# A change to a kernel

A Trainium2 kernel in raw Bass. Each change is traced through the code before it is run; then its result is given, and at the end why.

## The inputs

From the reference program:

~~~python
kernel_name = 'mk_adj_ffn_d2_adj_r2_d947f9'
~~~

The reference program's inputs, by name, type and shape:

~~~text
x: float32 [128, 128, 128]
adj: int32 [128, 128, 128]
L0_gnn_W: float32 [128, 128]
L0_gnn_a_1: float32 [128, 1]
L0_gnn_a_2: float32 [128, 1]
L0_gnn_a_12: float32 [128, 128]
L0_gnn_W_1: float32 [128, 128]
L0_gnn_W_2: float32 [128, 128]
L0_ffn_W_gat: float32 [128, 16]
L0_ffn_att_src: float32 [4, 4]
L0_ffn_att_dst: float32 [4, 4]
L0_ffn_b_gat: float32 [16]
L0_ffn_ln_gamma: float32 [16]
L0_ffn_ln_beta: float32 [16]
L0_ffn_W1: float32 [4, 128, 256]
L0_ffn_b1: float32 [4, 256]
L0_ffn_W2: float32 [4, 256, 128]
L0_ffn_b2: float32 [4, 128]
L0_ffn_edge_index: int32 [2, 524288]
L1_gnn_Wqkv: float32 [384, 128]
L1_gnn_bqkv: float32 [384]
L1_gnn_Wo: float32 [128, 128]
L1_gnn_bo: float32 [128]
L1_gnn_ln1_g: float32 [128]
L1_gnn_ln1_b: float32 [128]
L1_gnn_W1: float32 [512, 128]
L1_gnn_b1: float32 [512]
L1_gnn_W2: float32 [128, 512]
L1_gnn_b2: float32 [128]
L1_gnn_ln2_g: float32 [128]
L1_gnn_ln2_b: float32 [128]
L1_ffn_Wr: float32 [128, 8]
L1_ffn_W1s: float32 [128, 512]
L1_ffn_b1s: float32 [512]
L1_ffn_W2s: float32 [512, 128]
L1_ffn_b2s: float32 [128]
L1_ffn_W1p: float32 [8, 128, 512]
L1_ffn_b1p: float32 [8, 512]
L1_ffn_W2p: float32 [8, 512, 128]
L1_ffn_b2p: float32 [8, 128]
~~~

## The kernel

This version passes the check below. Parts that the changes do not touch are left out, as marked.

~~~python
from contextlib import ExitStack
import numpy as np
import concourse.bass as bass
from concourse import mybir
from concourse.alu_op_type import AluOpType as ALU
ACT = mybir.ActivationFunctionType
AX = mybir.AxisListType.X
F32 = mybir.dt.float32
BF16 = mybir.dt.bfloat16
I32 = mybir.dt.int32
U32 = mybir.dt.uint32
P = 128
Q = 4
T = Q * P
GT = 9
GE = GT * P
ST = 8
NINTH = 16
RING = 12
H0, E0 = 4, 4
VW = H0 * (1 + E0)
PW = H0 + VW
H1 = 8
HD = P // H1
E1 = 8
FC = 4
EPS = 1e-5
NEG = 9e15
FAR = 1e30
HI, LO = 16, 8
CT = 64
SKIP = float(2**23)
PER = (100, 177)
class Steps:
    def __init__(self, sem, names):
        self.sem, self.names, self.n = sem, {s: k + 1 for k, s in enumerate(names)}, len(names)
        assert len(self.names) == len(names)
    def at(self, i, name):
        return (i + 1) * self.n + self.names[name]
class Chain:
    def __init__(self, sem, per):
        self.sem, self.per, self.n, self.i = sem, per, 0, 0
    def turn(self, i):
        self.i, self.n = i, 0
    def count(self, ins):
        self.n += 1
        ins.then_inc(self.sem, 1)
    def wait(self, eng):
        eng.wait_ge(self.sem, self.i * self.per + self.n)
    def end(self):
        assert self.n == self.per, (self.n, self.per)
def program(nc, a, NB, NE):
    NCH = NB // Q
    M = NB * P
    CE = NE // P // NCH
    SG = CE // ST
    assert SG * ST == CE and SG % 2 == 0
    FR = P * P * 4
    FILLS = 2 * -(-(NE + (NB + 8) * GE) // (2 * FR))
    CAP = FILLS * FR
    TURNS = (NE // GE + NB + 3) // 2
    FILLED = 16 * FILLS // 2
    sorted_edges = nc.dram_tensor("sorted_edges", (CAP, 2), U32, kind="Internal").ap()
    node_rows = nc.dram_tensor("node_rows", (M, PW), F32, kind="Internal").ap()
    expert_rows = nc.dram_tensor("expert_rows", (M, E0, P), F32, kind="Internal").ap()
    with ExitStack() as ctx:
        def sb(name, shape, dt=F32):
            return ctx.enter_context(nc.sbuf_tensor(name, shape, dt))
        def psum(name, shape, dt=F32):
            return ctx.enter_context(nc.psum_tensor(name, shape, dt))
        def sem(name):
            return ctx.enter_context(nc.semaphore(name))
        X = sb("X", [P, NB, P])
        pay = sb("pay", [P, NB, PW])
        dnf = sb("dn", [P, max(NB * H0, T)])
        dn = dnf[:, 0:NB * H0].rearrange("p (b h) -> p b h", h=H0)
        mixT = dnf[0:E1 + 1, 0:T]
        dm3 = sb("dm3", [P, NB, 3, 2 * H0], BF16)
        Og = sb("Og", [P, 2, GT, P], BF16)
        ring = sb("ring", [P, RING, GT, PW])
        ringf = ring[:, :, :, :].rearrange("p r k f -> p (r k f)")
        place = {"f_W1": ringf[:, 0:1024].rearrange("p (e f m) -> p e f m", e=E0, f=2),
                 "f_W2": ringf[:, 1024:2048].rearrange("p (e f m) -> p e f m", e=E0, f=2),
                 "g_W": ringf[:, 2048:2176], "g_a12": ringf[:, 2176:2304], "g_W1": ringf[:, 2304:2432],
                 "g_W2": ringf[:, 2432:2560],
                 "f_b2": Og[:, :, :, :].bitcast(F32).rearrange("p o k e -> p (o k e)")[0:1, 0:E0 * P]}
        w = {}
        wl = []
        for name, shape in (
            ("g_W", [P, P]), ("g_a12", [P, P]), ("g_W1", [P, P]), ("g_W2", [P, P]), ("g_a1", [P, 1]), ("g_a2", [P, 1]),
            ("f_Wgat", [P, H0 * E0]), ("f_asrc", [P, H0 * E0]), ("f_adst", [P, H0 * E0]), ("f_bgat", [P, H0 * E0]),
            ("f_gam", [P, H0 * E0]), ("f_bet", [P, H0 * E0]),
            ("f_W1", [P, E0, 2, P]), ("f_b1", [P, E0, 2]), ("f_W2", [P, E0, 2, P]), ("f_b2", [1, E0 * P]),
            ("a_Wqkv", [P, 3 * P]), ("a_bqk", [P, 2]), ("a_bv", [1, P]), ("a_Wo", [P, P]), ("a_bo", [1, P]),
            ("a_g1", [P, P]), ("a_b1", [P, P]), ("a_g2", [P, P]), ("a_b2", [P, P]),
# ... lines 96 to 98 left out
        ):
            w[name] = place.get(name)
            if w[name] is None:
                w[name] = sb(name, shape)[tuple(slice(None) for _ in shape)]
            wl.append((w[name], a[name]))
        ident = sb("ident", [P, P])
        identb = sb("identb", [P, P], BF16)
        iota = sb("iota", [P, P], BF16)
        before = sb("before", [P, P], BF16)
# ... lines 108 to 111 left out
        ones1 = sb("ones1", [1, P])
        headmask = sb("headmask", [P, H1])
        lower = sb("lower", [P, E1, E1])
        adjc = sb("adjc", [P, Q, P], I32)
        words = sb("words", [P, max(4 * CE, GT * P // 2)])
        assert CE == P
        srcc, dstc, tmpi = (words[:, k * CE:(k + 1) * CE].bitcast(I32) for k in range(3))
        far = words[:, 3 * CE:4 * CE]
        dhi = sb("dhi", [P, CE], BF16)
        rec = sb("rec", [P, CE, 2], U32)
        pos = sb("pos", [P, ST])
        idx = sb("idx", [P, 2, ST], U32)
        recs = sb("recs", [P, 2, ST, 2], U32)
        neg = sb("neg", [P, Q, P])
        negf = neg[:, :, :].rearrange("p q j -> p (q j)")
        starts, tot, toti = negf[:, 0:NB + 1], negf[:, P + 1:P + 1 + NB], negf[:, 2 * P + 1:2 * P + 3 + NB].bitcast(I32)
        gstart = sb("gstart", [1, NB + 2], I32)
        bst = sb("bst", [P, Q, 6])
        mv = sb("mv", [P, Q, 2])
# ... lines 131 to 146 left out
        big2 = sb("big2", [P, 8, P])
        big3 = sb("big3", [P, 8, P])
        stage = sb("stage", [P, 2, 1, GT, PW])
        gidx = sb("gidx", [P, 2, 1, GT, 2], U32)
        ring_dst = sb("ring_dst", [P, RING, GT, 2], U32)
        OT = words[:, :].bitcast(BF16)[:, 0:GT * P].rearrange("p (k e) -> p k e", k=GT)
        zg = sb("zg", [P, GT, H0])
        eg = sb("eg", [P, GT, H0])
        Vg = sb("Vg", [P, GT, VW])
        V3 = sb("V3", [P, GT, 3, VW], BF16)
        agg = sb("agg", [P, Q, VW])
        xTb = sb("xTb", [P, T])
        mix0 = sb("mix0", [P, Q, E0])
        mixw = sb("mixw", [P, Q, E1 + 1])
        ffh = [t[:, 4 * h:4 * h + 4, :].rearrange("p a b -> p (a b)") for t in (big1, big2) for h in range(2)]
        gates = sb("gates", [P, Q, E1])
        pairs = big1[:, 0:4, :].rearrange("p a (b c) -> p (a b) c", c=E1)
        cmp1 = pairs[:, 0:Q * E1, :].rearrange("p (q a) c -> p q a c", q=Q)
        cmp2 = pairs[:, Q * E1:2 * Q * E1, :].rearrange("p (q a) c -> p q a c", q=Q)
# ... lines 166 to 170 left out
        rows_b = yb[:, :, :, :].bitcast(BF16).rearrange("p q e f -> p (q e f)")
        hi1 = rows_b[:, 0:2 * CT * HI].rearrange("p (o n) -> p o n", o=2)
        lo1 = rows_b[:, 2 * CT * HI:2 * CT * (HI + LO)].rearrange("p (o n) -> p o n", o=2)
        O = hid1[:, 2:4, :].bitcast(BF16).rearrange("p o (k b) -> p o k b", k=ST)
        pR = psum("pR", [P, 8, P])
        pS = psum("pS", [P, 8, P])
        p4 = psum("p4", [P, T])
        p4b = p4[:, :].bitcast(BF16).rearrange("p (k e) -> p k e", e=P)
        p5 = psum("p5", [P, T])
        p5b = p5[:, T - P // 2:T].bitcast(BF16)
        p6 = psum("p6", [P, T])
        p7 = psum("p7", [P, T])
        weights_in = sem("weights_in")
        edges_in = sem("edges_in")
        x_in = sem("x_in")
        consts = sem("consts")
        counted_onehot = sem("counted_onehot")
        counted = sem("counted")
        bases_ready = sem("bases_ready")
# ... lines 190 to 200 left out
        chaing = sem("chaing")
# ... lines 202 to 205 left out
        ring_out = sem("ring_out")
        ring_filled = sem("ring_filled")
        ring_freed = sem("ring_freed")
        y_in = sem("y_in")
        adj_in = sem("adj_in")
        result_out = sem("result_out")
        vwork = {0: ["xn"], 5: ["masked"], 6: ["prob"], 9: ["zmin"], 10: ["x1"], 11: ["xn1"], 13: ["pay"]}
        twork = {1: ["xT"], 2: ["hT"], 3: ["gT", "ay"], 4: ["logits"], 7: ["PT", "hpT"], 8: ["hout"], 12: ["xT1", "hrow"]}
        for e in range(E0):
            twork[12 + e] = twork.get(12 + e, []) + [f"up0_{e}", f"up1_{e}", f"down{e}"]
        ahead = lambda name, g: [f"{name}{g + 1}"] if g + 1 < SG else []
        V1 = Steps(sem("vector_1"), ["onehot0"] + [s for g in range(SG) for s in [f"prod{g}", f"idx{g}"] + ahead("onehot", g) + vwork.get(g, [])])
        T1 = Steps(sem("tensor_1"), ["rank0"] + [s for g in range(SG) for s in [f"ranked{g}"] + ahead("rank", g) + twork.get(g, [])])
        A1 = Steps(sem("scalar_1"), ["xT", "hT", "gT", "ay", "exp", "PT", "hpT", "elu", "xT1"]
                   + [f"{s}{e}" for e in range(E0) for s in ("gelu0_", "gelu1_", "y")])
        VG = Steps(sem("vector_g"), ["z", "next_onehot", "parts"])
        TG = Steps(sem("tensor_g"), ["dstscore", "next_T", "sums"])
        AG = Steps(sem("scalar_g"), ["exp", "next_T"])
        qs = range(Q)
        order = list(range(1, E1 + 1)) + [0]
        V2 = Steps(sem("vector_2"), ["agg", "mask", "gexp0", "allowed", "x2", "xn", "keys0", "add0", "max0", "keys1"]
                   + [s for q in qs for s in ([f"add{q + 1}", f"max{q + 1}"] if q < Q - 1 else [])
                      + ([f"keys{q + 2}"] if q < Q - 2 else []) + [f"ctx{q}"]] + ["y1", "xn3", "gexp", "gate"])
        T2 = Steps(sem("tensor_2"), ["maskT", "xT", "qT", "kT", "v", "scores0"]
                   + [s for q in qs for s in ([f"scores{q + 1}"] if q < Q - 1 else []) + [f"PT{q}", f"ctx{q}"]]
                   + ["ctxT", "attn", "y1T"] + [f"ffup{f}" for f in range(FC)] + ["ff", "xT3", "router", "mixT"])
        A2 = Steps(sem("scalar_2"), ["gate0", "xT", "qT", "kT", "v"]
                   + [f"{s}{q}" for q in qs for s in ("exp", "PT")]
                   + ["ctxT", "y1T"] + [f"relu{f}" for f in range(FC)] + ["xT3", "rexp", "mixT"])
        VB = Steps(sem("vector_b"), [f"mix{e}" for e in order])
        TB = Steps(sem("tensor_b"), [f"{s}{e}" for e in order for s in ("up0_", "up1_", "up2_", "up3_", "down")])
        AB = Steps(sem("scalar_b"), [f"gelu{f}_{e}" for e in order for f in range(FC)])
        block = ctx.enter_context(nc.Block())
        sorted_tiles = sorted_edges[0:CAP // GE * GE, :].rearrange("(g p k) w -> p g k w", p=P, k=GT)
        CH1, CH2 = PER
        @block.sync
        def _(sp):
            def wait(sm_, value):
                sp.wait_ge(sm_, value)
                sp.sem_inc(passed, 1)
# ... lines 246 to 250 left out
            def load_chunk(c):
                sp.dma_start(adjc[:, :, :], a["adj"].rearrange("b i j -> i b j")[:, bass.ds(c * Q, Q), :]).then_inc(chunk_in, 16)
                sp.dma_start(srcc, e_view[0][:, bass.ds(c * CE, CE)]).then_inc(chunk_in, 16)
                sp.dma_start(dstc, e_view[1][:, bass.ds(c * CE, CE)]).then_inc(chunk_in, 16)
            sp.wait_ge(bases_ready, 1)
            sp.dma_start(X[:, :, :], a["x"].rearrange("b n f -> n b f")).then_inc(x_in, 16)
# ... lines 257 to 273 left out
            def load_idx(it, h):
                sp.dma_start(gidx[:, h, :, :, :], sorted_tiles[:, bass.ds(it * 2 + h, 1), :, :]).then_inc(gidx_in[h], 16)
# ... lines 276 to 278 left out
            with sp.Fori(0, turns) as it:
                for h in range(2):
                    slot = (it % (RING // 2)) * 2 + h
                    wait(gathered[h], 16 * GT * (it + 1))
                    wait(ring_freed, it * 2 + h + 1)
                    sp.dma_start(ring[:, bass.ds(slot, 1), :, :], stage[:, h, :, :, :]).then_inc(ring_out, 16)
# ... lines 285 to 292 left out
        def _(pool):
# ... lines 294 to 317 left out
            pool.wait_ge(consts, 15)
            pool.tensor_copy(identb[:, :], ident[:, :]).then_inc(consts, 1)
            pool.affine_select(out=headmask[:, :], in_=headmask[:, :], compare_op=ALU.is_ge, fill=0.0, base=HD - 1,
                               pattern=[[HD, H1]], channel_multiplier=-1).then_inc(consts, 1)
# ... lines 322 to 336 left out
            pool.wait_ge(V1.sem, V1.at(NCH - 1, "pay"))
            pool.partition_all_reduce(gmall[:, :], gmx[:, :], P, bass.bass_isa.ReduceOp.max).then_inc(guard_ready, 1)
            turns = pool.value_load(gstart[0:1, NB + 1:NB + 2], min_val=1, max_val=TURNS)
            with pool.Fori(0, turns) as it:
# ... lines 341 to 349 left out
        def _(act):
            act.wait_ge(weights_in, 16 * len(wl))
            act.wait_ge(consts, 17)
            act.activation(sm[:, 15:16], zero[:, 0:1], ACT.Copy).then_inc(A1.sem, A1.n)
            def copy(steps, i, name, dst, src, *waits):
                for st, what in waits:
                    act.wait_ge(st.sem, st.at(i, what))
                act.activation(dst, src, ACT.Copy).then_inc(steps.sem, 1)
            with act.Fori(0, NCH) as c:
                copy(A1, c, "xT", xT[:, :], p4[:, :], (T1, "xT"))
# ... lines 360 to 365 left out
                copy(A1, c, "PT", bufD[:, :], p4[:, :], (T1, "PT"))
                copy(A1, c, "hpT", bufB[:, :], p5[:, :], (T1, "hpT"))
                act.wait_ge(V1.sem, V1.at(c, "zmin"))
                act.activation(bufC[:, :], bufC[:, :], ACT.Exp).then_inc(A1.sem, 1)
                copy(A1, c, "xT1", xT[:, :], p5[:, :], (T1, "xT1"))
                for e in range(E0):
                    for f in range(2):
                        act.wait_ge(T1.sem, T1.at(c, f"up{f}_{e}"))
                        act.activation(hid[:, f, :], pS[:, 4 * f:4 * f + 4, :], ACT.Gelu,
                                       bias=w["f_b1"][:, e, f:f + 1]).then_inc(A1.sem, 1)
                    act.wait_ge(T1.sem, T1.at(c, f"down{e}"))
                    if e == 0:
                        act.wait_ge(stores_done, c + 1)
                    act.activation(yb[:, :, e, :], p7[:, :].rearrange("p (q f) -> p q f", q=Q), ACT.Copy).then_inc(A1.sem, 1)
            act.wait_ge(stores_done, NCH + 1)
            act.wait_ge(chunk_in, 48 * (NCH + 1))
            act.activation(sm[:, 15:16], zero[:, 0:1], ACT.Copy).then_inc(A2.sem, A2.n)
            act.wait_ge(tables_ready, 1)
            act.activation(dn, dn, ACT.Exp).then_inc(guard_ready, 1)
            act.activation(sm[:, 14:15], zero[:, 0:1], ACT.Copy).then_inc(AB.sem, AB.n)
            def transposed_rows():
                act.activation(OT[:, 0:8, :], p4b, ACT.Copy)
                return act.activation(OT[:, 8, :], p5b, ACT.Copy)
            act.wait_ge(TG.sem, TG.at(-1, "next_T"))
            transposed_rows().then_inc(AG.sem, AG.n)
            def load_y(c):
                act.dma_start(yb[:, :, :, :], expert_rows.rearrange("(b n) e f -> n b e f", n=P)[:, bass.ds(c * Q, Q), :, :]).then_inc(y_in, 16)
            def load_adj(c):
                act.dma_start(adjc[:, :, :], a["adj"].rearrange("b i j -> i b j")[:, bass.ds(c * Q, Q), :]).then_inc(adj_in, 16)
            load_y(0)
            load_adj(0)
            def back(c, s):
                e = order[s]
                for f in range(FC):
                    act.wait_ge(TB.sem, TB.at(c, f"up{f}_{e}"))
                    act.activation(hid1[:, f, :], pR[:, 4 * (f % 2):4 * (f % 2) + 4, :], ACT.Gelu,
                                   bias=w["m_b1"][:, e, f:f + 1]).then_inc(AB.sem, 1)
            def store(c):
                act.wait_ge(VB.sem, VB.at(c, "mix0"))
                act.dma_start(a["out"].rearrange("b n f -> n b f")[:, bass.ds(c * Q, Q), :],
                              X[:, bass.ds(c * Q, Q), :]).then_inc(result_out, 16)
            def front(c, behind):
                for q in qs:
                    g0 = act.value_load(gstart[0:1, bass.ds(c * Q + q, 1)], min_val=0, max_val=CAP // GE)
                    g1 = act.value_load(gstart[0:1, bass.ds(c * Q + q + 1, 1)], min_val=1, max_val=CAP // GE)
                    with act.Fori(g0, g1) as g:
                        act.wait_ge(VG.sem, VG.at(g, "z"))
                        act.activation(eg[:, :, :], zg[:, :, :], ACT.Exp).then_inc(AG.sem, 1)
                        act.wait_ge(TG.sem, TG.at(g, "next_T"))
                        transposed_rows().then_inc(AG.sem, 1)
                behind(0)
                act.wait_ge(V2.sem, V2.at(c, "mask"))
                load_adj((c + 1) % NCH)
                act.wait_ge(V2.sem, V2.at(c, "gexp0"))
                act.activation(small2[:, 0:Q * E0], small[:, 0:Q * E0], ACT.Exp).then_inc(A2.sem, 1)
                behind(1)
                behind(2)
                act.wait_ge(V2.sem, V2.at(c, "x2"))
                load_y((c + 1) % NCH)
                copy(A2, c, "xT", xT[:, :], p4[:, :], (T2, "xT"))
                act.wait_ge(T2.sem, T2.at(c, "qT"))
                act.activation(bufA[:, :], p5[:, :], ACT.Identity, bias=w["a_bqk"][:, 0:1]).then_inc(A2.sem, 1)
                act.wait_ge(T2.sem, T2.at(c, "kT"))
                act.activation(bufB[:, :], p4[:, :], ACT.Identity, bias=w["a_bqk"][:, 1:2]).then_inc(A2.sem, 1)
                act.wait_ge(T2.sem, T2.at(c, "v"))
                act.activation(vext[:, :, :, 0:HD].rearrange("p q h d -> p (q h) d"),
                               p5[:, :].rearrange("p (q d) -> p q d", d=HD), ACT.Copy).then_inc(A2.sem, 1)
                behind(3)
                for q in qs:
                    act.wait_ge(V2.sem, V2.at(c, f"max{q}"))
                    act.activation(big2[:, :, :], big2[:, :, :], ACT.Exp, scale=HD ** -0.5).then_inc(A2.sem, 1)
                    if q < 2:
                        behind(4 + q)
                    act.wait_ge(T2.sem, T2.at(c, f"PT{q}"))
                    act.activation(big3[:, 0:4, :], p4[:, :].rearrange("p (h i) -> p h i", h=4), ACT.Copy)
                    act.activation(big3[:, 4:8, :], p6[:, :].rearrange("p (h i) -> p h i", h=4), ACT.Copy).then_inc(A2.sem, 1)
                copy(A2, c, "ctxT", bufA[:, :], p4[:, :], (T2, "ctxT"))
                behind(6)
# ... lines 444 to 464 left out
        def _(pe):
# ... lines 466 to 468 left out
            with pe.Fori(0, NE // P // CT // 2) as i:
                for o in range(2):
# ... lines 471 to 474 left out
                    m.then_inc(counted, 1)
            pe.wait_ge(counted_onehot, NE // P // CT + 1)
            for h in range(2):
                m = pe.matmul(pS[:, 4 * h:4 * h + 4, :], big3[:, 0, :], big1[:, 4 * h:4 * h + 4, :], start=True, stop=True)
# ... lines 479 to 484 left out
            def rank(c, g):
                pe.wait_ge(V1.sem, V1.at(c, f"onehot{g}"))
                for h in range(2):
                    m = pe.matmul(pR[:, 4 * h:4 * h + 4, 0:NB], before[:, :], O[:, g % 2, 4 * h:4 * h + 4, 0:NB],
                                  start=False, stop=False, skip_group_check=True)
                m.then_inc(T1.sem, 1)
            def ranked(c, g):
                pe.wait_ge(V1.sem, V1.at(c, f"prod{g}"))
                for h in range(2):
                    m = pe.matmul(pR[:, 4 * h:4 * h + 4, 0:NB], notbefore[:, :], O[:, g % 2, 4 * h:4 * h + 4, 0:NB],
                                  start=False, stop=False, skip_group_check=True)
                m.then_inc(T1.sem, 1)
            def turn(dst, src, inc, who=ident):
                for q in qs:
                    m = pe.transpose(dst[:, q * P:(q + 1) * P], src[:, q * P:(q + 1) * P], ident[:, :])
                m.then_inc(inc.sem, 1)
            def flat(t):
                return t[:, :, :].rearrange("p q f -> p (q f)")
            def rows_bias(dst, q, bias, start=False):
                return pe.matmul(dst[:, q * P:(q + 1) * P], ones1[:, :], bias, start=start, stop=True)
            def slices(c):
                def s_xT():
                    pe.wait_ge(V1.sem, V1.at(c, "xn"))
                    turn(p4, flat(xn), T1)
                def s_hT():
                    pe.wait_ge(A1.sem, A1.at(c, "xT"))
                    pe.matmul(p5[:, :], w["g_W"][:, :], xT[:, :], start=True, stop=True).then_inc(T1.sem, 1)
                def s_gT():
                    pe.wait_ge(A1.sem, A1.at(c, "hT"))
                    pe.matmul(p4[:, :], w["g_a12"][:, :], bufA[:, :], start=True, stop=True).then_inc(T1.sem, 1)
                    for q in qs:
                        m = pe.matmul(p6[:, q:q + 1], bufA[:, q * P:(q + 1) * P], w["g_a2"][:, :], start=True, stop=True)
                    m.then_inc(T1.sem, 1)
                def s_logits():
                    pe.wait_ge(A1.sem, A1.at(c, "gT"))
                    for q in qs:
                        m = pe.matmul(p5[:, q * P:(q + 1) * P], bufB[:, q * P:(q + 1) * P], bufA[:, q * P:(q + 1) * P],
                                      start=True, stop=True)
                    m.then_inc(T1.sem, 1)
                def s_PT():
                    pe.wait_ge(V1.sem, V1.at(c, "prob"))
                    turn(p4, bufC, T1)
                    pe.wait_ge(A1.sem, A1.at(c, "PT"))
                    for q in qs:
                        m = pe.matmul(p5[:, q * P:(q + 1) * P], xn[:, q, :], bufD[:, q * P:(q + 1) * P], start=True, stop=True)
                    m.then_inc(T1.sem, 1)
                def s_hout():
                    pe.wait_ge(A1.sem, A1.at(c, "hpT"))
                    for q in qs:
                        pe.matmul(p4[:, q * P:(q + 1) * P], xT[:, q * P:(q + 1) * P], w["g_W1"][:, :], start=True, stop=False)
                        m = pe.matmul(p4[:, q * P:(q + 1) * P], bufB[:, q * P:(q + 1) * P], w["g_W2"][:, :], start=False, stop=True)
                    m.then_inc(T1.sem, 1)
                def s_hrow():
                    pe.wait_ge(V1.sem, V1.at(c, "xn1"))
                    turn(p5, flat(xn), T1)
                    pe.wait_ge(A1.sem, A1.at(c, "xT1"))
                    for q in qs:
                        m = pe.matmul(p6[:, q * 16:(q + 1) * 16], xT[:, q * P:(q + 1) * P], w["f_Wgat"][:, :], start=True, stop=True)
                    m.then_inc(T1.sem, 1)
                def s_expert(e):
                    for f in range(2):
                        if e > 0:
                            pe.wait_ge(A1.sem, A1.at(c, f"gelu{f}_{e - 1}"))
                        pe.matmul(pS[:, 4 * f:4 * f + 4, :], w["f_W1"][:, e, f, :], xT[:, :], start=True, stop=True).then_inc(T1.sem, 1)
                    for f in range(2):
                        pe.wait_ge(A1.sem, A1.at(c, f"gelu{f}_{e}"))
                    if e > 0:
                        pe.wait_ge(A1.sem, A1.at(c, f"y{e - 1}"))
                    for q in qs:
                        for f in range(2):
                            pe.matmul(p7[:, q * P:(q + 1) * P], hid[:, f, q * P:(q + 1) * P], w["f_W2"][:, e, f, :],
                                      start=(f == 0), stop=False)
                        m = rows_bias(p7, q, w["f_b2"][0:1, e * P:(e + 1) * P])
                    m.then_inc(T1.sem, 1)
                return {1: [s_xT], 2: [s_hT], 3: [s_gT], 4: [s_logits], 7: [s_PT], 8: [s_hout],
                        12: [s_hrow, lambda: s_expert(0)]} | {12 + e: [lambda e=e: s_expert(e)] for e in range(1, E0)}
            with pe.Fori(0, NCH) as c:
# ... lines 562 to 565 left out
                    if g + 1 < SG:
                        rank(c, g + 1)
                    for slice_ in work.get(g, []):
                        slice_()
            pe.wait_ge(A1.sem, A1.at(NCH - 1, f"y{E0 - 1}"))
            for steps in (T2, TB):
                pe.matmul(p7[:, 0:P], ident[:, :], ident[:, :], start=True, stop=True).then_inc(steps.sem, steps.n)
            def transposed_rows(g):
                for k in range(GT):
                    m = pe.transpose(p4b[:, k, :] if k < 8 else p5b, og(g)[:, k, :], identb[:, :])
                return m
            def og(g):
                return Og[:, bass.ds(g % 2, 1), :, :].rearrange("p o k e -> p (o k) e")
            pe.wait_ge(VG.sem, VG.at(-1, "next_onehot"))
            transposed_rows(0).then_inc(TG.sem, TG.n)
            def up(c, s):
                e = order[s]
                for f in range(FC):
                    if f >= 2:
                        pe.wait_ge(AB.sem, AB.at(c, f"gelu{f - 2}_{e}"))
                    elif s > 0:
                        pe.wait_ge(AB.sem, AB.at(c, f"gelu{f + 2}_{order[s - 1]}"))
                    pe.matmul(pR[:, 4 * (f % 2):4 * (f % 2) + 4, :], w["m_W1"][:, e, f, :], xTb[:, :], start=True, stop=True).then_inc(TB.sem, 1)
# ... lines 589 to 602 left out
            def front(c, up, down):
                pe.wait_ge(A2.sem, A2.at(c - 1, "mixT"))
                for q in qs:
                    pe.matmul(p6[:, q * 3 * VW:(q + 1) * 3 * VW], onesb[:, :], zerob[:, 0:3 * VW], start=True, stop=False, skip_group_check=True)
                    g0 = pe.value_load(gstart[0:1, bass.ds(c * Q + q, 1)], min_val=0, max_val=CAP // GE)
                    g1 = pe.value_load(gstart[0:1, bass.ds(c * Q + q + 1, 1)], min_val=1, max_val=CAP // GE)
                    with pe.Fori(g0, g1) as g:
                        pe.wait_ge(AG.sem, AG.at(g - 1, "next_T"))
                        for k in range(GT):
                            for part in range(3):
                                m = pe.matmul(p5[:, k * 8:(k + 1) * 8], OT[:, k, :],
                                              dm3[:, bass.ds(c * Q + q, 1), part, :].rearrange("p o f -> p (o f)"),
                                              start=(part == 0), stop=(part == 2))
                        m.then_inc(TG.sem, 1)
                        pe.wait_ge(VG.sem, VG.at(g, "next_onehot"))
                        transposed_rows(g + 1).then_inc(TG.sem, 1)
                        pe.wait_ge(VG.sem, VG.at(g, "parts"))
                        for k in range(GT):
                            m = pe.matmul(p6[:, q * 3 * VW:(q + 1) * 3 * VW], og(g)[:, k, :],
                                          V3[:, k, :, :].rearrange("p s f -> p (s f)"), start=False, stop=False,
                                          skip_group_check=True)
                        m.then_inc(TG.sem, 1)
                pe.wait_ge(V2.sem, V2.at(c, "mask"))
                turn(p6, bufC, T2)
# ... lines 627 to 630 left out
                up(2)
                pe.wait_ge(AG.sem, AG.at(g1 - 1, "next_T"))
                pe.sem_inc(passed, 1)
                pe.wait_ge(V2.sem, V2.at(c, "xn"))
                turn(p4, flat(xn), T2)
                down(2)
                pe.wait_ge(A2.sem, A2.at(c, "xT"))
                pe.matmul(p5[:, :], w["a_Wqkv"][:, 0:P], xT[:, :], start=True, stop=True).then_inc(T2.sem, 1)
                pe.matmul(p4[:, :], w["a_Wqkv"][:, P:2 * P], xT[:, :], start=True, stop=True).then_inc(T2.sem, 1)
                pe.wait_ge(A2.sem, A2.at(c, "qT"))
# ... lines 641 to 645 left out
                def scores(q):
                    pe.wait_ge(V2.sem, V2.at(c, f"keys{q}"))
                    if q > 0:
                        pe.wait_ge(V2.sem, V2.at(c, f"add{q - 1}"))
                    for h in range(2):
                        m = pe.matmul(pS[:, 4 * h:4 * h + 4, :], bufA[:, q * P:(q + 1) * P], big1[:, 4 * h:4 * h + 4, :],
                                      start=True, stop=True)
                    m.then_inc(T2.sem, 1)
                scores(0)
                down(3)
                for q in qs:
                    if q < Q - 1:
                        scores(q + 1)
                    if q < 2:
                        up(4 + q)
                    pe.wait_ge(A2.sem, A2.at(c, f"exp{q}"))
                    for h in range(H1):
                        m = pe.transpose((p4, p6)[h // 4][:, h % 4 * P:(h % 4 + 1) * P], big2[:, h, :], ident[:, :])
# ... lines 664 to 684 left out
                for f in range(FC):
                    if f >= 2:
                        pe.wait_ge(A2.sem, A2.at(c, f"relu{f - 2}"))
                    pe.matmul(pS[:, 4 * (f % 2):4 * (f % 2) + 4, :], w["a_W1"][:, f, :], xT[:, :], start=True, stop=True).then_inc(T2.sem, 1)
                for f in range(FC):
                    pe.wait_ge(A2.sem, A2.at(c, f"relu{f}"))
# ... lines 691 to 718 left out
        def _(vec):
            def cols(t):
                return t[:, :].rearrange("p (q f) -> p q f", q=Q)
# ... lines 722 to 724 left out
            def do(chain, ins, bare=False):
                chain.count(ins)
                chain.wait(vec)
                if bare:
                    vec.sem_inc(passed, 1)
            def sig(steps, i, name, ins, bare=False):
                ins.then_inc(steps.sem, 1)
                vec.wait_ge(steps.sem, steps.at(i, name))
                if bare:
                    vec.sem_inc(passed, 1)
            NT = NE // P
# ... lines 736 to 750 left out
            vec.wait_ge(counted, 2 + NT // CT)
            do(setup, vec.tensor_copy(small[:, 0:ST * LO], p7[:, 0:ST * LO]))
            vec.tensor_tensor(big1[:, :, :].rearrange("p k (a b) -> p k a b", a=HI),
                              ident[:, :].rearrange("p (k a) -> p k a", k=ST).unsqueeze(3).broadcast_to([P, ST, HI, LO]),
# ... lines 755 to 757 left out
            cnt = yb[:, :, :, :].rearrange("p q e f -> p (q e) f")[:, 0:ST, 0:NB]
            do(setup, vec.tensor_copy(cnt, pS[:, :, 0:NB]))
            do(setup, vec.tensor_reduce(tot, cnt.rearrange("p k b -> p b k"), AX, ALU.add))
            do(setup, vec.tensor_scalar(toti[:, 0:NB], tot, float(GE - 1), None, op0=ALU.add))
            do(setup, vec.tensor_single_scalar(toti[:, 0:NB], toti[:, 0:NB], 7, op=ALU.arith_shift_right))
            do(setup, vec.tensor_scalar(toti[:, 0:NB], toti[:, 0:NB], float(-(-2**16 // GT)), None, op0=ALU.mult))
            do(setup, vec.tensor_single_scalar(toti[:, 0:NB], toti[:, 0:NB], NINTH, op=ALU.arith_shift_right))
            do(setup, vec.tensor_copy(tot, toti[:, 0:NB]))
            do(setup, vec.tensor_scalar(tot, tot, 1.0, None, op0=ALU.max))
            do(setup, vec.memset(starts[:, 0:1], 0.0))
            do(setup, vec.tensor_tensor_scan(starts[:, 1:NB + 1], tot, zero[:, 0:NB], 0.0, ALU.add, ALU.add))
            do(setup, vec.tensor_copy(gstart[0:1, 0:NB + 1], starts[0:1, :]))
            do(setup, vec.tensor_scalar(toti[0:1, 0:1], starts[0:1, NB:NB + 1], 2.0, None, op0=ALU.add))
            do(setup, vec.tensor_single_scalar(gstart[0:1, NB + 1:NB + 2], toti[0:1, 0:1], 1, op=ALU.arith_shift_right))
            do(setup, vec.tensor_scalar(big1[:, 0, 0:NB], starts[:, 0:NB], float(GE), None, op0=ALU.mult))
            for k in range(1, ST):
                do(setup, vec.tensor_tensor(big1[:, k, 0:NB], big1[:, k - 1, 0:NB], cnt[:, k - 1, :], ALU.add))
            do(setup, vec.memset(gmx[:, :], -3e38))
            vec.memset(sm[:, 12:13], 0.0).then_inc(V1.sem, V1.n)
            vec.memset(sm[:, 13:14], 0.0).then_inc(bases_ready, 1)
            def inv_sqrt(chain, var, n=Q):
                v, y, t = nb_[:, 0:n, 0], nb_[:, 0:n, 1], nb_[:, 0:n, 2]
                do(chain, vec.tensor_scalar(v, var, EPS, None, op0=ALU.add))
                do(chain, vec.tensor_single_scalar(nbi[:, 0:n], nb_[:, 0:n, 0].bitcast(I32), 1, op=ALU.arith_shift_right))
                do(chain, vec.tensor_scalar(y.bitcast(I32), nbi[:, 0:n], -1.0, float(0x5F3759DF), op0=ALU.mult, op1=ALU.add))
                for r in range(3):
                    do(chain, vec.tensor_tensor(t, y, y, ALU.mult))
                    do(chain, vec.scalar_tensor_tensor(t, t, -0.5, v, ALU.mult, ALU.mult))
                    do(chain, vec.scalar_tensor_tensor(y if r < 2 else rstd[:, 0:n], t, 1.5, y, ALU.add, ALU.mult))
            def norm(chain, src, dst, last=None):
                for q in qs:
                    chain.count(vec.bn_stats(bst[:, q, :], src(q)))
# ... lines 790 to 803 left out
            def over(t, n):
                return t.unsqueeze(2)
            def stage1(c):
                xq = lambda q: X[:, bass.ds(c * Q + q, 1), :].rearrange("p o f -> p (o f)")
                xc = X[:, bass.ds(c * Q, Q), :]
                def w_xn():
                    vec.sem_inc(passed, 1)
                    norm(c1, xq, lambda q: xn[:, q, :], (V1, c, "xn"))
                def w_masked():
                    vec.wait_ge(T1.sem, T1.at(c, "logits"))
                    vec.wait_ge(A1.sem, A1.at(c, "ay"))
                    do(c1, vec.tensor_tensor(cols(bufC), cols(p5), sm[:, 0:Q].unsqueeze(2).broadcast_to([P, Q, P]), ALU.add))
                    do(c1, vec.scalar_tensor_tensor(bufC[:, :], bufC[:, :], 0.2, bufC[:, :], ALU.mult, ALU.max))
                    do(c1, vec.tensor_scalar(cols(bufD), adjc[:, :, :], 0.0, None, op0=ALU.is_gt))
                    do(c1, vec.tensor_tensor(bufC[:, :], bufC[:, :], bufD[:, :], ALU.mult))
                    do(c1, vec.tensor_scalar(bufD[:, :], bufD[:, :], NEG, -NEG, op0=ALU.mult, op1=ALU.add))
                    do(c1, vec.tensor_tensor(bufC[:, :], bufC[:, :], bufD[:, :], ALU.add))
                    do(c1, vec.tensor_reduce(sm[:, 4:8], cols(bufC), AX, ALU.max))
                    sig(V1, c, "masked", vec.tensor_tensor(cols(bufC), cols(bufC), sm[:, 4:8].unsqueeze(2).broadcast_to([P, Q, P]), ALU.subtract))
                def w_prob():
                    vec.wait_ge(A1.sem, A1.at(c, "exp"))
                    do(c1, vec.tensor_reduce(sm[:, 4:8], cols(bufC), AX, ALU.add))
                    do(c1, vec.reciprocal(sm[:, 8:12], sm[:, 4:8]))
                    sig(V1, c, "prob", vec.tensor_tensor(cols(bufC), cols(bufC), sm[:, 8:12].unsqueeze(2).broadcast_to([P, Q, P]), ALU.mult))
                def w_zmin():
                    vec.wait_ge(T1.sem, T1.at(c, "hout"))
                    sig(V1, c, "zmin", vec.tensor_scalar(bufC[:, :], p4[:, :], 0.0, None, op0=ALU.min))
                def w_x1():
                    vec.wait_ge(A1.sem, A1.at(c, "elu"))
                    do(c1, vec.scalar_tensor_tensor(bufC[:, :], p4[:, :], 0.0, bufC[:, :], ALU.max, ALU.add))
                    sig(V1, c, "x1", vec.scalar_tensor_tensor(xc, cols(bufC), -1.0, xc, ALU.add, ALU.add))
                def w_xn1():
                    vec.sem_inc(passed, 1)
                    norm(c1, xq, lambda q: xn[:, q, :], (V1, c, "xn1"))
# ... lines 838 to 863 left out
                def onehot(g):
                    prev = T1.at(c, f"ranked{g - 2}") if g >= 2 else T1.at(c - 1, f"ranked{SG - 2 + g}")
                    vec.wait_ge(T1.sem, prev)
                    sig(V1, c, f"onehot{g}", vec.tensor_tensor(
                        O[:, g % 2, :, 0:NB], iota[:, 0:NB].unsqueeze(1).broadcast_to([P, ST, NB]),
                        dhi[:, g * ST:(g + 1) * ST].unsqueeze(2).broadcast_to([P, ST, NB]), ALU.is_equal))
# ... lines 870 to 887 left out
            do(cm, vec.tensor_tensor(guard, dn, gmall[:, :].unsqueeze(1).broadcast_to([P, NB, H0]), ALU.add))
            do(cm, vec.scalar_tensor_tensor(guard, guard, 0.2, guard, ALU.mult, ALU.max))
            do(cm, vec.tensor_scalar(guard, guard, -1.0, None, op0=ALU.mult))
            do(cm, vec.tensor_tensor(dn, dn, pay[:, :, 0:H0], ALU.add))
            do(cm, vec.scalar_tensor_tensor(dn, dn, 0.2, dn, ALU.mult, ALU.max))
            vec.tensor_tensor(dn, dn, guard, ALU.add).then_inc(tables_ready, 1)
            vec.wait_ge(tables_ready, 1)
# ... lines 895 to 898 left out
            vec.wait_ge(guard_ready, 2)
            weighted = pay[:, :, H0:PW].rearrange("p b (h f) -> p b h f", h=H0)
            do(cm, vec.tensor_tensor(weighted, weighted, dn.unsqueeze(3).broadcast_to([P, NB, H0, 1 + E0]), ALU.mult))
            do(cm, vec.memset(mixw[:, :, :], 1.0))
            for k, steps in enumerate((V2, VB)):
                vec.memset(sm[:, 12 + k:13 + k], 0.0).then_inc(steps.sem, steps.n)
            vec.memset(small2[:, 0:1], 0.0).then_inc(ring_freed, RING)
            def onehot_rows(g):
                dst = ring_dst[:, bass.ds(g % RING, 1), :, :].rearrange("p o k w -> p (o k) w").bitcast(F32)[:, :, 1:2]
                return vec.tensor_tensor(Og[:, bass.ds(g % 2, 1), :, :].rearrange("p o k e -> p (o k) e"),
                                         iota[:, :].unsqueeze(1).broadcast_to([P, GT, P]), dst.broadcast_to([P, GT, P]), ALU.is_equal)
            vec.wait_ge(ring_filled, 1)
            onehot_rows(0).then_inc(VG.sem, VG.n)
            def top2(v, n, sel):
                a, b = cmp1[:, :, 0:n, 0:n], cmp2[:, :, 0:n, 0:n]
                other, own = v.unsqueeze(2).broadcast_to([P, Q, n, n]), v.unsqueeze(3).broadcast_to([P, Q, n, n])
                do(c2, vec.tensor_tensor(a, other, own, ALU.is_gt))
                do(c2, vec.tensor_tensor(b, other, own, ALU.is_equal))
                do(c2, vec.tensor_tensor(b, b, lower[:, 0:n, 0:n].unsqueeze(1).broadcast_to([P, Q, n, n]), ALU.mult))
                do(c2, vec.tensor_tensor(a, a, b, ALU.add))
                do(c2, vec.tensor_reduce(sel, a, AX, ALU.add))
                do(c2, vec.tensor_scalar(sel, sel, 1.5, None, op0=ALU.is_lt))
            def per_q(t):
                return t.unsqueeze(2)
            def back(c, s):
                cb.turn(c)
# ... lines 925 to 929 left out
                if e == 0:
                    sig(VB, c, "mix0", vec.tensor_tensor(xc, cols(p7), xc, ALU.add))
                    return
                for q in qs:
                    m = vec.scalar_tensor_tensor(xq(q), p7[:, q * P:(q + 1) * P], mixw[:, q, e:e + 1], xq(q), ALU.mult, ALU.add)
                    if q < Q - 1:
                        cb.count(m)
                    else:
                        sig(VB, c, f"mix{e}", m)
            def front(c, behind):
# ... lines 940 to 942 left out
                for q in qs:
                    g0 = vec.value_load(gstart[0:1, bass.ds(c * Q + q, 1)], min_val=0, max_val=CAP // GE)
                    g1 = vec.value_load(gstart[0:1, bass.ds(c * Q + q + 1, 1)], min_val=1, max_val=CAP // GE)
                    with vec.Fori(g0, g1) as g:
                        cg.turn(g)
                        rows = ring[:, bass.ds(g % RING, 1), :, :].rearrange("p o k f -> p (o k) f")
                        vec.wait_ge(TG.sem, TG.at(g, "dstscore"))
                        d8 = p5[:, 0:GT * 8].rearrange("p (k f) -> p k f", k=GT)
                        do(cg, vec.tensor_tensor(zg[:, :, :], rows[:, :, 0:H0], d8[:, :, 0:H0], ALU.add))
                        do(cg, vec.scalar_tensor_tensor(zg[:, :, :], zg[:, :, :], 0.2, zg[:, :, :], ALU.mult, ALU.max))
                        sig(VG, g, "z", vec.tensor_tensor(zg[:, :, :], zg[:, :, :], d8[:, :, H0:2 * H0], ALU.add))
                        vec.wait_ge(ring_filled, g + 2)
                        vec.wait_ge(TG.sem, TG.at(g - 1, "sums"))
                        onehot_rows(g + 1).then_inc(VG.sem, 1)
                        vec.wait_ge(AG.sem, AG.at(g, "exp"))
                        vec.tensor_tensor(Vg[:, :, :].rearrange("p k (h f) -> p k h f", h=H0),
                                          rows[:, :, H0:PW].rearrange("p k (h f) -> p k h f", h=H0),
                                          eg[:, :, :].unsqueeze(3).broadcast_to([P, GT, H0, 1 + E0]), ALU.mult).then_inc(ring_freed, 1)
                        vec.wait_ge(ring_freed, g + RING + 1)
                        do(cg, vec.tensor_copy(V3[:, :, 0, :], Vg[:, :, :]))
                        do(cg, vec.tensor_tensor(Vg[:, :, :], Vg[:, :, :], V3[:, :, 0, :], ALU.subtract))
                        do(cg, vec.tensor_copy(V3[:, :, 1, :], Vg[:, :, :]))
                        vec.tensor_tensor(V3[:, :, 2, :], Vg[:, :, :], V3[:, :, 1, :], ALU.subtract).then_inc(VG.sem, 1)
                        cg.end()
                vec.wait_ge(TG.sem, TG.at(g1 - 1, "sums"))
                sig(V2, c, "agg", vec.tensor_reduce(agg[:, :, :], p6[:, 0:Q * 3 * VW].rearrange("p (q s f) -> p q f s", q=Q, s=3), AX, ALU.add))
                do(c2, vec.tensor_tensor(agg[:, :, :], agg[:, :, :], pay[:, bass.ds(c * Q, Q), H0:PW], ALU.add))
                vec.wait_ge(adj_in, 16 * (c + 1))
                sig(V2, c, "mask", vec.tensor_scalar(cols(bufC), adjc[:, :, :], 0.0, None, op0=ALU.is_gt))
                a5 = agg[:, :, :].rearrange("p q (h f) -> p q h f", h=H0)
                s3 = small[:, :].rearrange("p (q h) -> p q h", q=Q)
                t3 = small2[:, :].rearrange("p (q h) -> p q h", q=Q)
                s4 = small[:, :].rearrange("p (q h e) -> p q h e", q=Q, h=H0)
                den = sm[:, 0:16].rearrange("p (q h) -> p q h", q=Q)
                do(c2, vec.tensor_scalar(den, a5[:, :, :, 0], 1e-16, None, op0=ALU.add))
                do(c2, vec.reciprocal(den, den))
                do(c2, vec.tensor_tensor(s4, a5[:, :, :, 1:1 + E0], den.unsqueeze(3).broadcast_to([P, Q, H0, E0]), ALU.mult))
# ... lines 980 to 1020 left out
                def keys(q):
                    sig(V2, c, f"keys{q}", vec.tensor_tensor(big1[:, :, :], bufB[:, q * P:(q + 1) * P].unsqueeze(1).broadcast_to([P, H1, P]),
                                                            headmask[:, :].unsqueeze(2).broadcast_to([P, H1, P]), ALU.mult))
# ... lines 1024 to 1026 left out
                def shifted(q):
                    vec.wait_ge(T2.sem, T2.at(c, f"scores{q}"))
                    if q > 0:
                        vec.wait_ge(T2.sem, T2.at(c, f"PT{q - 1}"))
                    sig(V2, c, f"add{q}", vec.tensor_tensor(big2[:, :, :], pS[:, :, :], neg[:, q:q + 1, :].broadcast_to([P, H1, P]), ALU.add))
                    do(c2, vec.tensor_reduce(mxh[:, :], big2[:, :, :], AX, ALU.max))
                    sig(V2, c, f"max{q}", vec.tensor_tensor(big2[:, :, :], big2[:, :, :], mxh[:, :].unsqueeze(2).broadcast_to([P, H1, P]), ALU.subtract))
# ... lines 1034 to 1084 left out
_OUT = ((128, 128, 128), "float32")
# ... lines 1086 to 1113 left out
def kernel(**inputs):
    import concourse.bacc as bacc
    from concourse.bass_utils import run_bass_kernel_spmd
    nc = bacc.Bacc("TRN2", target_bir_lowering=False, num_devices=1)
    arrays, aps = {}, {}
    for name, v in laid_out(inputs).items():
        arrays[f"in_{name}"] = v
        aps[name] = nc.dram_tensor(f"in_{name}", v.shape, mybir.dt.from_np(v.dtype), kind="ExternalInput").ap()
    aps["out"] = nc.dram_tensor("out_x", _OUT[0], F32, kind="ExternalOutput").ap()
    program(nc, aps, NB=arrays["in_x"].shape[0], NE=arrays["in_edges"].shape[1])
    r = run_bass_kernel_spmd(nc, [arrays], core_ids=[0])
    return r.results[0]["out_x"]
~~~

## The check

Each version is built for the chip and then run in the instruction-level simulator with its race detector on. The run must end, and the outputs must be finite and agree with the reference within bounds. A version can fail by a data race, a semaphore race, a deadlock, NaN or inf, wrong values, a read of memory that it has not written, or a refusal by the build. The simulator fills memory that was never written with NaN and refuses most reads of bytes that still belong to an earlier tile.

## Change 1, to the kernel above

~~~diff
--- before.py
+++ after.py
@@ -16,7 +16,7 @@
 GE = GT * P
 ST = 8
 NINTH = 16
-RING = 12
+RING = 10
 H0, E0 = 4, 4
 VW = H0 * (1 + E0)
 PW = H0 + VW
@@ -58,7 +58,7 @@
     FR = P * P * 4
     FILLS = 2 * -(-(NE + (NB + 8) * GE) // (2 * FR))
     CAP = FILLS * FR
-    TURNS = (NE // GE + NB + 3) // 2
+    TURNS = (NE // GE + NB + 4) // 2
     FILLED = 16 * FILLS // 2
     sorted_edges = nc.dram_tensor("sorted_edges", (CAP, 2), U32, kind="Internal").ap()
     node_rows = nc.dram_tensor("node_rows", (M, PW), F32, kind="Internal").ap()
@@ -76,14 +76,14 @@
         dn = dnf[:, 0:NB * H0].rearrange("p (b h) -> p b h", h=H0)
         mixT = dnf[0:E1 + 1, 0:T]
         dm3 = sb("dm3", [P, NB, 3, 2 * H0], BF16)
-        Og = sb("Og", [P, 2, GT, P], BF16)
+        Og = sb("Og", [P, 3, GT, P], BF16)
         ring = sb("ring", [P, RING, GT, PW])
         ringf = ring[:, :, :, :].rearrange("p r k f -> p (r k f)")
+        ogf = Og[:, :, :, :].bitcast(F32).rearrange("p o k e -> p (o k e)")
         place = {"f_W1": ringf[:, 0:1024].rearrange("p (e f m) -> p e f m", e=E0, f=2),
                  "f_W2": ringf[:, 1024:2048].rearrange("p (e f m) -> p e f m", e=E0, f=2),
-                 "g_W": ringf[:, 2048:2176], "g_a12": ringf[:, 2176:2304], "g_W1": ringf[:, 2304:2432],
-                 "g_W2": ringf[:, 2432:2560],
-                 "f_b2": Og[:, :, :, :].bitcast(F32).rearrange("p o k e -> p (o k e)")[0:1, 0:E0 * P]}
+                 "g_W": ogf[:, 0:P], "g_a12": ogf[:, P:2 * P], "g_W1": ogf[:, 2 * P:3 * P], "g_W2": ogf[:, 3 * P:4 * P],
+                 "f_b2": ogf[0:1, 4 * P:(4 + E0) * P]}
         w = {}
         wl = []
         for name, shape in (
@@ -118,7 +118,8 @@
         srcc, dstc, tmpi = (words[:, k * CE:(k + 1) * CE].bitcast(I32) for k in range(3))
         far = words[:, 3 * CE:4 * CE]
         dhi = sb("dhi", [P, CE], BF16)
-        rec = sb("rec", [P, CE, 2], U32)
+        parts = sb("parts", [P, max(2 * CE, GT * 3 * VW // 2)])
+        rec = parts[:, 0:2 * CE].bitcast(U32).rearrange("p (c w) -> p c w", w=2)
         pos = sb("pos", [P, ST])
         idx = sb("idx", [P, 2, ST], U32)
         recs = sb("recs", [P, 2, ST, 2], U32)
@@ -153,7 +154,7 @@
         zg = sb("zg", [P, GT, H0])
         eg = sb("eg", [P, GT, H0])
         Vg = sb("Vg", [P, GT, VW])
-        V3 = sb("V3", [P, GT, 3, VW], BF16)
+        V3 = parts[:, 0:GT * 3 * VW // 2].bitcast(BF16).rearrange("p (k s f) -> p k s f", k=GT, s=3)
         agg = sb("agg", [P, Q, VW])
         xTb = sb("xTb", [P, T])
         mix0 = sb("mix0", [P, Q, E0])
@@ -177,7 +178,7 @@
         p4 = psum("p4", [P, T])
         p4b = p4[:, :].bitcast(BF16).rearrange("p (k e) -> p k e", e=P)
         p5 = psum("p5", [P, T])
-        p5b = p5[:, T - P // 2:T].bitcast(BF16)
+        pSb = pS[:, 0, 0:P // 2].bitcast(BF16)
         p6 = psum("p6", [P, T])
         p7 = psum("p7", [P, T])
         weights_in = sem("weights_in")
@@ -218,9 +219,9 @@
         T1 = Steps(sem("tensor_1"), ["rank0"] + [s for g in range(SG) for s in [f"ranked{g}"] + ahead("rank", g) + twork.get(g, [])])
         A1 = Steps(sem("scalar_1"), ["xT", "hT", "gT", "ay", "exp", "PT", "hpT", "elu", "xT1"]
                    + [f"{s}{e}" for e in range(E0) for s in ("gelu0_", "gelu1_", "y")])
-        VG = Steps(sem("vector_g"), ["z", "next_onehot", "parts"])
+        VG = Steps(sem("vector_g"), ["z", "onehot_after_next", "parts"])
         TG = Steps(sem("tensor_g"), ["dstscore", "next_T", "sums"])
-        AG = Steps(sem("scalar_g"), ["exp", "next_T"])
+        AG = Steps(sem("scalar_g"), ["next_T", "exp"])
         qs = range(Q)
         order = list(range(1, E1 + 1)) + [0]
         V2 = Steps(sem("vector_2"), ["agg", "mask", "gexp0", "allowed", "x2", "xn", "keys0", "add0", "max0", "keys1"]
@@ -385,7 +386,7 @@
             act.activation(sm[:, 14:15], zero[:, 0:1], ACT.Copy).then_inc(AB.sem, AB.n)
             def transposed_rows():
                 act.activation(OT[:, 0:8, :], p4b, ACT.Copy)
-                return act.activation(OT[:, 8, :], p5b, ACT.Copy)
+                return act.activation(OT[:, 8, :], pSb, ACT.Copy)
             act.wait_ge(TG.sem, TG.at(-1, "next_T"))
             transposed_rows().then_inc(AG.sem, AG.n)
             def load_y(c):
@@ -409,10 +410,10 @@
                     g0 = act.value_load(gstart[0:1, bass.ds(c * Q + q, 1)], min_val=0, max_val=CAP // GE)
                     g1 = act.value_load(gstart[0:1, bass.ds(c * Q + q + 1, 1)], min_val=1, max_val=CAP // GE)
                     with act.Fori(g0, g1) as g:
+                        act.wait_ge(TG.sem, TG.at(g, "next_T"))
+                        transposed_rows().then_inc(AG.sem, 1)
                         act.wait_ge(VG.sem, VG.at(g, "z"))
                         act.activation(eg[:, :, :], zg[:, :, :], ACT.Exp).then_inc(AG.sem, 1)
-                        act.wait_ge(TG.sem, TG.at(g, "next_T"))
-                        transposed_rows().then_inc(AG.sem, 1)
                 behind(0)
                 act.wait_ge(V2.sem, V2.at(c, "mask"))
                 load_adj((c + 1) % NCH)
@@ -572,11 +573,11 @@
                 pe.matmul(p7[:, 0:P], ident[:, :], ident[:, :], start=True, stop=True).then_inc(steps.sem, steps.n)
             def transposed_rows(g):
                 for k in range(GT):
-                    m = pe.transpose(p4b[:, k, :] if k < 8 else p5b, og(g)[:, k, :], identb[:, :])
+                    m = pe.transpose(p4b[:, k, :] if k < 8 else pSb, og(g)[:, k, :], identb[:, :])
                 return m
             def og(g):
-                return Og[:, bass.ds(g % 2, 1), :, :].rearrange("p o k e -> p (o k) e")
-            pe.wait_ge(VG.sem, VG.at(-1, "next_onehot"))
+                return Og[:, bass.ds(g % 3, 1), :, :].rearrange("p o k e -> p (o k) e")
+            pe.wait_ge(VG.sem, VG.n)
             transposed_rows(0).then_inc(TG.sem, TG.n)
             def up(c, s):
                 e = order[s]
@@ -614,7 +615,7 @@
                                               dm3[:, bass.ds(c * Q + q, 1), part, :].rearrange("p o f -> p (o f)"),
                                               start=(part == 0), stop=(part == 2))
                         m.then_inc(TG.sem, 1)
-                        pe.wait_ge(VG.sem, VG.at(g, "next_onehot"))
+                        pe.wait_ge(VG.sem, VG.at(g - 1, "onehot_after_next"))
                         transposed_rows(g + 1).then_inc(TG.sem, 1)
                         pe.wait_ge(VG.sem, VG.at(g, "parts"))
                         for k in range(GT):
@@ -767,7 +768,7 @@
             do(setup, vec.memset(starts[:, 0:1], 0.0))
             do(setup, vec.tensor_tensor_scan(starts[:, 1:NB + 1], tot, zero[:, 0:NB], 0.0, ALU.add, ALU.add))
             do(setup, vec.tensor_copy(gstart[0:1, 0:NB + 1], starts[0:1, :]))
-            do(setup, vec.tensor_scalar(toti[0:1, 0:1], starts[0:1, NB:NB + 1], 2.0, None, op0=ALU.add))
+            do(setup, vec.tensor_scalar(toti[0:1, 0:1], starts[0:1, NB:NB + 1], 3.0, None, op0=ALU.add))
             do(setup, vec.tensor_single_scalar(gstart[0:1, NB + 1:NB + 2], toti[0:1, 0:1], 1, op=ALU.arith_shift_right))
             do(setup, vec.tensor_scalar(big1[:, 0, 0:NB], starts[:, 0:NB], float(GE), None, op0=ALU.mult))
             for k in range(1, ST):
@@ -905,10 +906,12 @@
             vec.memset(small2[:, 0:1], 0.0).then_inc(ring_freed, RING)
             def onehot_rows(g):
                 dst = ring_dst[:, bass.ds(g % RING, 1), :, :].rearrange("p o k w -> p (o k) w").bitcast(F32)[:, :, 1:2]
-                return vec.tensor_tensor(Og[:, bass.ds(g % 2, 1), :, :].rearrange("p o k e -> p (o k) e"),
+                return vec.tensor_tensor(Og[:, bass.ds(g % 3, 1), :, :].rearrange("p o k e -> p (o k) e"),
                                          iota[:, :].unsqueeze(1).broadcast_to([P, GT, P]), dst.broadcast_to([P, GT, P]), ALU.is_equal)
             vec.wait_ge(ring_filled, 1)
-            onehot_rows(0).then_inc(VG.sem, VG.n)
+            onehot_rows(0)
+            vec.wait_ge(ring_filled, 2)
+            onehot_rows(1).then_inc(VG.sem, VG.n)
             def top2(v, n, sel):
                 a, b = cmp1[:, :, 0:n, 0:n], cmp2[:, :, 0:n, 0:n]
                 other, own = v.unsqueeze(2).broadcast_to([P, Q, n, n]), v.unsqueeze(3).broadcast_to([P, Q, n, n])
@@ -951,9 +954,9 @@
                         do(cg, vec.tensor_tensor(zg[:, :, :], rows[:, :, 0:H0], d8[:, :, 0:H0], ALU.add))
                         do(cg, vec.scalar_tensor_tensor(zg[:, :, :], zg[:, :, :], 0.2, zg[:, :, :], ALU.mult, ALU.max))
                         sig(VG, g, "z", vec.tensor_tensor(zg[:, :, :], zg[:, :, :], d8[:, :, H0:2 * H0], ALU.add))
-                        vec.wait_ge(ring_filled, g + 2)
+                        vec.wait_ge(ring_filled, g + 3)
                         vec.wait_ge(TG.sem, TG.at(g - 1, "sums"))
-                        onehot_rows(g + 1).then_inc(VG.sem, 1)
+                        onehot_rows(g + 2).then_inc(VG.sem, 1)
                         vec.wait_ge(AG.sem, AG.at(g, "exp"))
                         vec.tensor_tensor(Vg[:, :, :].rearrange("p k (h f) -> p k h f", h=H0),
                                           rows[:, :, H0:PW].rearrange("p k (h f) -> p k h f", h=H0),
~~~

### Trace

1. Hunks in order.
 - `RING` 12 to 10: buffers `ring`, `ring_dst`, the seed of `ring_freed`, slot indices.
 - `TURNS` numerator +3 to +4: bound of the turn register.
 - `Og` gets 3 slots. `ogf` is its F32 view. `g_W`, `g_a12`, `g_W1`, `g_W2` and `f_b2` live in it.
 - `parts` holds both `rec` and `V3`.
 - `p5b` becomes `pSb`, in the first bank of `pS`.
 - VG step renamed. AG order is now `["next_T", "exp"]`.
 - ACT loop: row copy before exp. PE loop: slot `g % 3`, waits one group earlier.
 - Setup: turn count from `starts + 3`. DVE: two onehots primed, `g + 2` made in the loop, `ring_filled` waited to `g + 3`.

2. Do the placed weights fit? PW = 4 + 20 = 24, so a ring slot is 9*24 = 216 floats and ten are 2160. `f_W1` and `f_W2` end at 2048. `ogf` has 3*9*128/2 = 1728 floats, and its weights end at (4+4)*128 = 1024. None overlap.

3. Space: ring loses 2*216*4 = 1728 bytes and Og gains 2304. `rec` (1024) and `V3` (1080) become one buffer of max(256, 270)*4 = 1080, which saves 1024. The net is -448 bytes per partition, and `ring_dst` shrinks too.

4. Are the views well formed? `parts[:, 0:256]` as U32 gives 128 by 2. `parts[:, 0:270]` as BF16 gives 540 = 9*3*20, contiguous per k, so the `(s f)` merge holds. `pS[:, 0, 0:64]` as BF16 gives 128 columns, 256 bytes, starting on a word with even length. The Trainium skill says a 2-byte transpose places each element correctly in that form. ACT may read bf16 from PSUM.

5. Can a onehot overwrite a weight in use? `onehot_rows(0)` and `onehot_rows(1)` cover floats 0 to 1151, hence all weights. They follow `vec.wait_ge(guard_ready, 2)`. ACT adds its part on the `dn` Exp, after its loop waited `T1.at(c, "down3")` for the last chunk. PE reads `g_W..g_W2` and `f_b2` no later than that increment, and matmuls finish in program order. The reads precede the writes.

6. `V3` against `rec`: `rec` carries records of the sorting stage, in partly unseen lines. The first `V3` write is in group 0, after `guard_ready` 2, which rests on ACT's `stores_done` and `chunk_in` waits and on pool's wait for `V1.at(NCH - 1, "pay")`. DVE itself is past stage 1. The unseen reader cannot be named; no printed line puts it later.

7. Semaphore start values. VG is primed with 3, TG with 3, AG with 2. PE's first wait is `VG.n` = 3, met only by `onehot_rows(1)`. DVE is a strict FIFO, so onehot 0 is complete as well; the two write different slots. ACT waits `TG.at(-1, "next_T")` = 2, then adds 2.

8. Group 0. PE waits AG at 1 (AG is 2), writes p5 with dstscore and TG is 4. It waits `VG.at(-1, "onehot_after_next")` = 2 (VG is 3), transposes group 1 into p4 and pS, and TG is 5. ACT waits TG 5, copies to `OT`, AG is 3. DVE waits TG 4, makes z, VG 4. It waits `ring_filled` 3 and `TG.at(-1, "sums")` = 3, writes Og slot 2, VG 5. ACT waits VG 4, exp, AG 4. DVE waits `AG.at(0, "exp")` = 4, makes Vg and V3, VG 6. PE waits 6, sums, TG 6. No cycle appears.

9. Group 7. PE needs AG at 15, the copy of rows 7 made in ACT's trip 6. It then needs VG 7*3+2 = 23, onehot 8 from DVE's trip 6. DVE writes onehot 9 into slot 0, last held by group 6; `TG.at(6, "sums")` = 24 says those reads are over. Slots 1 (group 7) and 2 (group 8) stay intact. Three slots are enough.

10. `OT`: ACT overwrites it in trip g after TG next_T(g), which follows dstscore(g) on PE, the last reader of the old rows. p4 and pS: PE overwrites them in trip g+1 only after `AG.at(g, "next_T")`, attached to the second copy on FIFO ACT. Both copies precede it.

11. Bank question: PE now transposes while DVE may read `d8` from p5. The skill makes any overlap of two engines on one bank and quadrant an error. The targets are p4 and the first bank of pS, neither being p5. The next p5 write, dstscore(g+1), follows PE's `VG.at(g, "parts")` wait, hence z(g).

12. Who else touches pS bank 0? In setup a PE matmul writes it and DVE copies it to `cnt`; in stage 1 the expert matmuls write it and gelu reads it. PE waits `A1.at(NCH - 1, "y3")` before priming, after all gelus. In stage 2 `scores`, `shifted`, ffup and relu use it. Scores(0) comes after PE's `AG.at(g1 - 1, "next_T")`, so ACT's copy of lookahead rows is over. The next chunk's transposes follow `A2.at(c - 1, "mixT")`, behind relu and the gate chain. The deferred `up` writes pR and its mix reads p7, so neither meets pS. `down` is partly left out, so nothing is claimed from it.

13. Do the transposes damage an accumulation? They clear the bits of p4 and of pS bank 0. The open group is in p6, seeded by its own `start=True`. Scores and ffup start with `start=True`. Nothing accumulates across them.

14. `zg` and `eg`: z(g+1) writes `zg` after DVE waited exp(g). Exp(g+1) writes `eg` after z(g+1), which follows the Vg product on DVE, itself confirmed by `wait_ge(ring_freed, g + RING + 1)`. V3 is rewritten after `TG.at(g - 1, "sums")`. These close.

15. Ring: fill r waits `ring_freed` r+1. With 10 seeded, r = 10 needs 11, the release of group 0, and its slot is (5 % 5)*2 = 0. The `ring_dst` entry for group g is read in trip g-2, before the release of g. Filling r = g+2 needs g+3 releases, while at least 10+g exist. DVE's lookahead cannot starve.

16. Last trip: with G groups DVE needs `ring_filled` G+2. Turns are (G+3)>>1, so G = 500 gives 251 turns and 502 fills, exactly enough; G = 501 gives 252 and 504. TURNS grew by the same 1 in its numerator. CE = 128 and NCH = 32 give NE = 524288, CAP = 786432, so 682 groups, against about 583 plus lookahead. In bounds. Lines 285 to 292, which may place the `ring_filled` increment, are left out; no verdict rests on them.

17. Chain counts: the `cg` instructions and the setup `do` calls are the same in number, so `end()` still agrees. `g % 3` is a non-power-of-two modulo, like `g % 12` and `it % 6` in the passing code, and its range 0 to 2 fits `Og`.

18. Weighing: no printed line leaves an unordered access or an unmet wait. The riskiest new access is the ninth transpose into pS bank 0, closed by PE's `AG.at(g1 - 1, "next_T")` before scores and by `A2.at(c - 1, "mixT")` before the next chunk. What remains is the left-out use of `rec`, `p5b` or the renamed step. The forecast is a pass.

Verdict before the run: it passes the check (chance of passing: 87 in 100).

### Result

The version passed the check.

## Why change 1 passed

A near version failed with a data race:

~~~text
PsumBankConflict: PSUM bank conflict (core 0): PE WRITE(p5) and the earlier DVE READ(p5) both use PSUM bank 5, partitions 0-31, and nothing orders them: the earlier instruction is DVE instruction #5138 and engine PE is only synchronized with DVE instructions through #5137.
Prior Instruction I-5622 : DVE TensorTensor out=[dt.float32@zg_set:[[36, 128], [1, 36]]] in=[dt.float32@ring_set:R[DVE_tmp_5629][[2160, 128], [24, 9], [1, 4]], dt.float32@p5_set:[[512, 128], [8, 9], [1, 4]]] op=AluOpType.add  update:S[chaing]++1
[cut]
~~~

From that version to this one:

~~~diff
--- before.py
+++ after.py
@@ -179,5 +179,5 @@
         p4b = p4[:, :].bitcast(BF16).rearrange("p (k e) -> p k e", e=P)
         p5 = psum("p5", [P, T])
-        p5b = p5[:, T - P // 2:T].bitcast(BF16)
+        pSb = pS[:, 0, 0:P // 2].bitcast(BF16)
         p6 = psum("p6", [P, T])
         p7 = psum("p7", [P, T])
@@ -387,5 +387,5 @@
             def transposed_rows():
                 act.activation(OT[:, 0:8, :], p4b, ACT.Copy)
-                return act.activation(OT[:, 8, :], p5b, ACT.Copy)
+                return act.activation(OT[:, 8, :], pSb, ACT.Copy)
             act.wait_ge(TG.sem, TG.at(-1, "next_T"))
             transposed_rows().then_inc(AG.sem, AG.n)
@@ -574,5 +574,5 @@
             def transposed_rows(g):
                 for k in range(GT):
-                    m = pe.transpose(p4b[:, k, :] if k < 8 else p5b, og(g)[:, k, :], identb[:, :])
+                    m = pe.transpose(p4b[:, k, :] if k < 8 else pSb, og(g)[:, k, :], identb[:, :])
                 return m
             def og(g):
~~~

The easiest place to break was the PSUM target of the ninth transpose. In trip g, PE issues `transposed_rows(g + 1)` after `VG.at(g - 1, "onehot_after_next")`. That value is 3g+2, and PE's wait for `parts` in the trip before already covered it with 3g+3. So PE can transpose while DVE is still reading group g's `d8` from p5 for `zg`.

In the near version the ninth transpose still went to `p5b`, the tail of p5. The message names `PE WRITE(p5)` against DVE's add that reads `p5_set` into `zg_set`, with PE synchronized only through the DVE instruction before it. The writer's own line is cut, but the lines that differ move only that ninth transpose and the copy that reads it, and the version with them passes, so the writer is that transpose. The disjoint columns do not help: the PSUM page says two engines on one bank and quadrant at once collide, whichever bytes they touch.

The passing version has `pSb = pS[:, 0, 0:P // 2].bitcast(BF16)` in all three places, so the early transposes touch only p4 and the first bank of pS. The next p5 write, dstscore(g+1), follows `pe.wait_ge(VG.sem, VG.at(g, "parts"))`, which comes after the read. Later writes to pS by `scores` follow `AG.at(g1 - 1, "next_T")`, so ACT's copy is over. The next chunk's transposes follow `A2.at(c - 1, "mixT")`.

The trace in hindsight. The forecast was right. Step 11 decided it: PE transposes during DVE's `d8` read, and no target is p5. Step 12 then cleared the new bank. The recounted values agree: 15, 23 and 24 in step 9, 251 turns with 502 fills in step 16, and -448 bytes in step 3. Step 7 infers completion of onehot 0 from the FIFO order of DVE's queue, which the pages do not state as completion order. Left-out lines carry step 6 (the reader of `rec`), part of step 12 (`down`) and the `ring_filled` increment in steps 15 and 16. The pass settles these for the simulator with this input only; the chip is not run.

To carry over. When a wait is relaxed so that PE writes PSUM one group earlier, list every bank and quadrant that write touches and check that each other engine's read or write there, at any column, is ordered before or after it.
